# A change to a kernel

A Trainium2 kernel in raw Bass. Each change is traced through the code before it is run; then its result is given, and at the end why.

## The inputs

From the reference program:

~~~python
kernel_name = 'mk_flamingo_gated_d1_seqx_r4_6e7309'
~~~

The reference program's inputs, by name, type and shape:

~~~text
x: float32 [4, 512, 512]
ctx_2048: float32 [4, 512, 512]
mask_BxSx4224_bf0: bool [4, 512, 1056]
g_xattn: float32 [1]
g_ffn: float32 [1]
L0_xattn_wq: float32 [512, 512]
L0_xattn_wk: float32 [512, 512]
L0_xattn_wv: float32 [512, 512]
L0_xattn_wo: float32 [512, 512]
L0_ffn_up_weight: float32 [2048, 512]
L0_ffn_down_weight: float32 [512, 2048]
L0_ffn_up_scale: float32 [2048]
L0_ffn_down_scale: float32 [512]
L0_ffn_output_scale: float32 [1]
~~~

## The kernel

This version passes the check below. Parts that the changes do not touch are left out, as marked.

~~~python
from contextlib import ExitStack
import concourse.bass as bass
from concourse import mybir
F32 = mybir.dt.float32
F32R = mybir.dt.float32r
ALU = mybir.AluOpType
ACT = mybir.ActivationFunctionType
AX = mybir.AxisListType
P = 128
HI, LO = 0, 1
PASSES = ((HI, HI), (HI, LO), (LO, HI))
def gated_block(nc, x, x_turned, ctx_kv, ctx_turned, g_xattn, g_ffn, wk, wq, wv, wo, ffn_w, up_scale, down_scale,
                output_scale, out):
    BATCH, ROWS, DIM = x.shape
    HC = ffn_w.shape[0]
    HG = HC // 2
    RT = ROWS // P
    DC = DIM // P
    KEYS = ctx_kv.shape[1] + ROWS
    KC = KEYS // P
    EPS = 1e-5
    SCALE = float(DIM) ** -0.5
    assert RT == 4 and DC == 4 and KC == 8 and HC == 16 and BATCH == 4
    W_O, W_K, W_Q, W_V = range(4)
    TURNS_BATCH = RT
    TURNS_ALL = RT + TURNS_BATCH * BATCH
    PROJS_FIRST = 2 * DC
    PROJS_BATCH = 4 * 4
    PROJS_ALL = PROJS_FIRST + PROJS_BATCH * (BATCH - 1) + 2 * 4
    SPLIT = {W_K: 0, W_Q: DC, W_V: 2 * DC, W_O: 3 * DC}
    def turn0(b):
        return RT + TURNS_BATCH * b
    def proj0(b):
        return PROJS_FIRST + PROJS_BATCH * b
    row_tiles = "(r p) d -> p r d"
# ... lines 36 to 40 left out
    with ExitStack() as stack:
        def sb(name, shape, dt=F32):
            return stack.enter_context(nc.sbuf_tensor(name, shape, dt))
        def pb(name, shape):
            return stack.enter_context(nc.psum_tensor(name, shape, F32))
        def sem(name):
            return stack.enter_context(nc.semaphore(name))
        A11, A12, A21, A22, S1, S2, S3, S4 = range(8)
        B11, B21, B22, T1, T3, T2, T4 = range(7)
        KB = 1024
        base, _ = nc.bump_sbuf(220 * KB)
        def at(name, kb, shape, dt=F32):
            return nc.alloc_sbuf_tensor_at(name, shape, dt, offset=base + kb * KB)
        rows = at("rows", 0, [P, BATCH * RT, DIM])
# ... lines 55 to 57 left out
        ctx_side = four_x[:, 2]
        new_side = four_x[:, 3]
        probsT = at("probsT", 160, [P, 2, KC, ROWS], F32R)
        probs = at("probs", 192, [P, RT, KEYS])
# ... lines 62 to 72 left out
        HALF = (slice(0, 2 * P), slice(2 * P, 4 * P))
        TOP, BOTTOM = slice(0, 2), slice(2, 4)
# ... lines 75 to 78 left out
        def q_left(i, s):
            if i == S3:
                return s3_op[:, s]
            buf, chunks, cols = {A11: (qT, TOP, 0), A12: (qT, BOTTOM, 0), A22: (qT, BOTTOM, 1), S1: (qT, TOP, 1),
                                 S2: (new_side, TOP, 0), S4: (new_side, TOP, 1)}[i]
            return buf[:, s, chunks, HALF[cols]]
        def t_place(i):
            k = (T1, T2, T3, T4).index(i)
            return slice(2 * k, 2 * k + 2)
        def key_right(i, s):
            if i in (B11, B21):
                return ctx_side[:, s, TOP if i == B11 else BOTTOM, :]
            if i == B22:
                return new_side[:, s, BOTTOM, :]
            return probsT[:, s, t_place(i), :]
        HR = 4
# ... lines 95 to 104 left out
        scaled_all = at("scaled", 200, [P, RT, DIM])
        SQ = 32
        pair_normed = at("pair_normed", 192, [P, RT, DIM])
        pair_squares = at("pair_squares", 200, [P, RT, DIM])
        late_normed = at("late_normed", 200, [P, 2, DIM])
        late_squares = normed
        PAIRS = ((2, 3), (0, 1))
        probs_squares = at("probs_squares", 160, [P, RT, ROWS])
        squares_placed = at("squares_placed", 176, [P, KC, ROWS])
        probs_rows = nc.dram_tensor("probs_rows", (BATCH, ROWS, ROWS), F32).ap()
        probs_rows_v = probs_rows.rearrange("b (c p) q -> b p c q", p=P)
        probs_squares_v = probs_rows.rearrange("b (j n) (t i a) -> b t i n j a", n=SQ, i=P // SQ, a=SQ)
        def placed_part(h):
            first = PAIRS[h][0] * P
            return slice(None), slice(0, RT), slice(first, first + 2 * P)
        def scaled(c, r):
            return normed[:, r, :] if c == 1 else scaled_all[:, r, :]
        def hid1(q):
            return hid1_slots[:, (q + HG) % HC, :]
        def right(i):
            return ops_a[:, i] if i < 4 else ops_b[:, i - 4]
# ... lines 126 to 135 left out
        block_rows = nc.dram_tensor("block_rows", (BATCH, DIM, ROWS), F32).ap()
        block_rows_v = block_rows.rearrange("b (c p) k -> b p c k", p=P)
        squares_v = block_rows.rearrange("b (j a) (r i n) -> b i a r j n", a=SQ, i=P // SQ, n=SQ)
        rows_away = nc.dram_tensor("rows_away", (P, 2 * RT, DIM), F32).ap()
        row_facts = nc.dram_tensor("row_facts", (BATCH - 1, 2, RT, P), F32).ap()
# ... lines 141 to 157 left out
        def wide(r):
            return score[r // 2][:, r % 2, :]
        def turn_bank(n):
            if n < RT:
                return proj[:, n - 2, :] if n >= 2 else turn[:, n, :]
            return turn[:, n % 4, :] if n % 4 < 2 else score[1][:, n % 4 - 2, :]
        def proj_bank(n):
            if n < DC:
                return wide(n)
            i = (n - PROJS_FIRST) % PROJS_BATCH
            return turn[:, i - 6, :] if n >= PROJS_FIRST and i in (6, 7) else proj[:, n % 2, :]
        small_in, ctx_in, out_stored = map(sem, ("small_in", "ctx_in", "out_stored"))
        x0_in = [sem(f"x0_in{i}") for i in range(RT)]
# ... lines 171 to 182 left out
        turned, turn_hi, turn_lo = map(sem, ("turned", "turn_hi", "turn_lo"))
        proj_done, proj_hi, proj_lo, raw_kq = map(sem, ("proj_done", "proj_hi", "proj_lo", "raw_kq"))
# ... lines 185 to 196 left out
            "block_stats_done", "block_moments", "block_eps", "block_rstd_done"))
        block_normed, block_turned = sem("block_normed"), sem("block_turned")
        probs_squared, placed_hi, placed_lo = map(sem, ("probs_squared", "placed_hi", "placed_lo"))
        squares_stored, placed = ([sem(f"{n}{h}") for h in range(2)] for n in ("squares_stored", "placed"))
        squares_out = [sem(f"squares_out{f}") for f in range(BATCH)]
        block_in = [sem(f"block_in{b}") for b in range(BATCH)]
        new_read, half_out = sem("new_read"), sem("half_out")
        x_sums, x_hi, x_ready = map(sem, ("x_sums", "x_hi", "x_ready"))
        up_done, p1_out, up_sums, relu_done = map(sem, ("up_done", "p1_out", "up_sums", "relu_done"))
        hid_hi, hid_ready = sem("hid_hi"), sem("hid_ready")
        down_done, acc_out, acc_scaled, out_ready = map(sem, ("down_done", "acc_out", "acc_scaled", "out_ready"))
        odd_scaled, pool_scaled, pool_out_ready = map(sem, ("odd_scaled", "pool_scaled", "pool_out_ready"))
        last_scaled = sem("last_scaled")
        ones_ready = sem("ones_ready")
        LAST = RT * (BATCH - 1)
        LAST_DOWNS = [(q, r) for r in (0, 1) for q in (HC - 4, HC - 3, HC - 2)] + [(HC - 1, 0), (HC - 1, 1)] + [
            (q, r) for r in (2, 3) for q in (HC - 4, HC - 3, HC - 2, HC - 1)]
        PAIR_END = [(HC - 2, 0), (HC - 2, 1), (HC - 1, 0), (HC - 1, 1), (HC - 2, 2), (HC - 1, 2), (HC - 2, 3), (HC - 1, 3)]
        def accumulated(c, r):
            if c % 2:
                return RT * (HC * c + HC - 1) + r + 1
            return RT * (HC * c + HC - 2) + PAIR_END.index((HC - 1, r)) + 1
        def chunk_down(n):
            c, q = n // HC, n % HC
            if c % 2 == 0 and q == HC - 2:
                return RT * (HC * c + HC - 2) + PAIR_END.index((q, RT - 1)) + 1
            return RT * (n + 1)
        def chunk_of(q):
            return q // 2 + HG * (q % 2)
        def last_down(r):
            return RT * (HC * BATCH - 4) + LAST_DOWNS.index((HC - 1, r)) + 1
        AT_P1, AT_P7, AT_P6, AT_P2, AT_P5, AT_P4, AT_P3 = range(7)
        AT_P17, AT_P16, AT_C22, AT_C21, AT_C12 = range(5)
        X_ORDER = (B11, B21, B22, T1, T3, T2, T4)
        SIGNS = [("down", 0), ("down", 4), ("down", 1), ("down", 5), ("up", 0), ("up", 1)]
        LATE_DOWN = (2, 6, 3, 7)
# ... lines 233 to 235 left out
        OWN_PLACE = [SIGNS.index(("down", i)) for i in LATE_DOWN[1:]]
        MAIN_PLACE = [n for n in range(len(SIGNS)) if n not in OWN_PLACE]
        def signs_at(kind, i):
            return SIGNS.index((kind, i)) + 1
        STORED = 16 * (P // SQ)
        SUM_ORDER = ((T1, T3, T2, T4), (T3, T1, T2, T4))
        def summed(pair, i):
            return 4 * pair + SUM_ORDER[pair].index(i) + 1
        def right_raw(pair, i):
            b_half = raw_x[pair]
            b11, b21, b12, b22 = b_half[:, 0, 0:2, :], b_half[:, 0, 2:4, :], b_half[:, 1, 0:2, :], b_half[:, 1, 2:4, :]
            if pair == 0:
                return {B11: b11, B21: b21, B22: b22, T1: b11, T3: b12, T2: b22, T4: b21}[i]
            return {B11: b11, B21: b21, B22: b22, T1: b12, T3: normed[:, 0:2, :], T2: normed[:, 2:4, :], T4: b21}[i]
        def product_done(g, k):
            return 7 * g + k + 1
        def sum_done(g, k):
            return 5 * g + k + 1
        def x_at(pair, i):
            return 7 * pair + X_ORDER.index(i) + 1
        LAST_POOL, LAST_DVE = 0, (1, 2, 3)
        SCORE_ORDER = (A11, S3, A12, S2, S1, A22, S4)
        SCORE_RIGHT = {A11: B11, S3: T3, A12: B21, S2: T2, S1: T1, A22: T4, S4: B22}
        TILE_ORDER = (2, 3, 0, 1)
        OLD, NEW = 0, 1
        T_SUMS, T_HI, T_LO = (T1, T3, T2, T4), (T1, T3, T2, T4, B22), (T3, T1, T2, T4, B22)
        S_SUMS, S_HI, S_LO = (S3, S2, S4, S1), (A11, S3, A12, S2, S4, S1), (A11, S3, A12, S2, S1, A22, S4)
        def nth(order, b, i):
            return len(order) * b + order.index(i) + 1
        def product_scored(b, i, t):
            return 14 * b + 2 * SCORE_ORDER.index(i) + t + 1
        def score_sum(b, k, t):
            return 10 * b + 2 * k + t + 1
        def kq_out(b, e):
            return 2 * DC * b + e + 1
        def values_out(b, i):
            return 2 * DC * b + i + 1
        def tile_done(b, t):
            return RT * b + TILE_ORDER.index(t) + 1
        def turned_split(b):
            return 2 * b
        def values_split(b):
            return 2 * b + 1
# ... lines 279 to 296 left out
            def store(t):
                sp.wait_ge(out_ready, t + 1)
                sp.dma_start(out_v[:, t, :], rows[:, t, :]).then_inc(out_stored, 16)
# ... lines 300 to 317 left out
            def store_squares(b, squares):
                sp.wait_ge(block_turned, RT * (b + 1))
                for i in range(P // SQ):
                    sp.dma_start(squares_v[b, i], squares[i * SQ:(i + 1) * SQ].rearrange(
                        "a r (j n) -> a r j n", n=SQ)).then_inc(squares_out[b], 16)
            def place_squares(b):
                for h, pair in enumerate(PAIRS):
                    for t in pair:
                        sp.wait_ge(probs_squared, tile_done(b, t))
                        for i in range(P // SQ):
                            sp.dma_start(probs_squares_v[b, t, i], probs_squares[i * SQ:(i + 1) * SQ, t].rearrange(
                                "n (j a) -> n j a", a=SQ)).then_inc(squares_stored[h], 16)
                sp.wait_ge(scored, product_scored(b, A22, 1))
                for h, pair in enumerate(PAIRS):
                    sp.wait_ge(squares_stored[h], 2 * STORED * (b + 1))
                    cols = slice(pair[0] * P, (pair[1] + 1) * P)
                    sp.dma_start(squares_placed[placed_part(h)], probs_rows_v[b][:, :, cols]).then_inc(placed[h], 16)
            def block_rows_back(b):
                sp.wait_ge(squares_out[b], STORED)
                sp.dma_start(raw_x[b // 2][:, b % 2], block_rows_v[b]).then_inc(block_in[b], 16)
            def context_rows(b):
                sp.wait_ge(ctx_ready, turned_split(b) + 1)
                sp.wait_ge(t_sums, nth(T_SUMS, b, T4))
                sp.dma_start(raw_ctx[:, :, :], ctx_v[b]).then_inc(ctx_in, 16)
            def next_rows(b):
                sp.wait_ge(ctx_ready, values_split(b - 1) + 1)
                sp.dma_start(turned_x[:, :, :], x_turned_v[b]).then_inc(turned_x_in, 16)
            def next_facts(b):
                sp.wait_ge(rstd_done, b)
                sp.wait_ge(means_out, b)
                sp.dma_start(row_facts[b - 1].rearrange("s r p -> p s r"), mean_rstd[:, :, :],
                             allow_slow_non_contiguous=True).then_inc(facts_stored, 16)
                sp.wait_ge(facts_stored, 16 * b)
                sp.wait_ge(scored, product_scored(b - 1, S3, 1))
                sp.dma_start(all_facts[:, :, :], row_facts[b - 1:b].rearrange("a s r p -> a s (r p)").broadcast_to(
                    [P, 2, ROWS])).then_inc(facts_in, 16)
# ... lines 354 to 422 left out
        def _(pool):
# ... lines 424 to 430 left out
            def inverse_std(n):
                pool.wait_ge(meanvar_done, RT * n + RT)
                pool.tensor_tensor(var_eps[:, :], mean_var[:, :, 1], eps[:, :], ALU.add).then_inc(eps_done, 1)
                pool.wait_ge(eps_done, RT + n)
                if n >= 2:
                    pool.wait_ge(facts_stored, 16 * (n - 1))
                pool.tensor_tensor(rstd[:, :], var_eps[:, :], minus_half[:, :], ALU.pow).then_inc(rstd_done, 1)
            def block_inverse_std(n):
                pool.wait_ge(block_moments, RT * n + RT)
                pool.tensor_tensor(block_var_eps[:, :], block_mean_var[:, :, 1], eps[:, :], ALU.add
                                   ).then_inc(block_eps, 1)
                pool.wait_ge(block_eps, n + 1)
                pool.tensor_tensor(block_rstd[:, :], block_var_eps[:, :], minus_half[:, :], ALU.pow
                                   ).then_inc(block_rstd_done, 1)
            def first_inverse_std(r):
                pool.wait_ge(eps_done, r + 1)
                pool.tensor_tensor(rstd[:, r:r + 1], var_eps[:, r:r + 1], minus_half[:, r:r + 1], ALU.pow
                                   ).then_inc(first_rstd, 1)
            def weight_low(w, i):
                pool.wait_ge(w_hi, SPLIT[w] + i + 1)
                pool.tensor_tensor(weights[:, w, LO, i, :], raw_of[w][:, i, :], weights[:, w, HI, i, :].bitcast(F32),
                                   ALU.subtract).then_inc(w_ready[w], 1)
            def context_low(n):
                pool.wait_ge(ctx_hi, n + 1)
                pool.tensor_tensor(ctx_side[:, LO], raw_ctx[:, :, :], ctx_side[:, HI].bitcast(F32),
                                   ALU.subtract).then_inc(ctx_ready, 1)
            first_inverse_std(0)
            first_inverse_std(1)
# ... lines 459 to 508 left out
        def _(pe):
            def turn_job(n, tiles):
                if n >= RT:
                    pe.wait_ge(turn_lo, n - 3)
                bank = turn_bank(n)
                for k, tile in enumerate(tiles):
                    last = pe.transpose(bank[:, k * P:(k + 1) * P], tile, ident[:, :])
                last.then_inc(turned, 1)
            def cols(src):
                return [src[:, k * P:(k + 1) * P] for k in range(4)]
            def product(bank, lhs, rhs, start, stop):
                for i, (l, r) in enumerate(PASSES):
                    last = pe.matmul(bank, lhs(l), rhs(r), start=start and i == 0, stop=stop and i == 2)
                return last
            def proj_job(n, terms):
                for i, (lhs, rhs) in enumerate(terms):
                    last = product(proj_bank(n), lhs, rhs, i == 0, i == len(terms) - 1)
                last.then_inc(proj_done, 1)
            def out_of(buf, c, lo, hi):
                return lambda s: buf[:, s, c, lo:hi]
            def feature_major(w, e):
                return [(out_of(weights[:, w], e, c * P, (c + 1) * P), out_of(xT, c, 0, ROWS)) for c in range(DC)]
            def v_terms(r):
                return [(out_of(xT, c, r * P, (r + 1) * P), out_of(weights[:, W_V], c, 0, DIM)) for c in range(DC)]
            def new_terms(e):
                return [(out_of(new_side, r, e * P, (e + 1) * P), out_of(probsT, DC + r, 0, ROWS)) for r in range(RT)]
            def old_terms(e):
                return [(out_of(ctx_side, r, e * P, (e + 1) * P), out_of(probsT, r, 0, ROWS)) for r in range(RT)]
            def score_bank(i, t):
                if i in (A11, A12):
                    return proj[:, t, :]
                return score[0 if i in (S3, A22) else 1][:, t, :]
            def score_product(b, i, t):
                for c in range(2):
                    for k, (l, r) in enumerate(PASSES):
                        last = pe.matmul(score_bank(i, t), q_left(i, l)[:, c, t * P:(t + 1) * P],
                                         key_right(SCORE_RIGHT[i], r)[:, c, :],
                                         start=i in (A11, S3, S2) and c == 0 and k == 0, stop=c == 1 and k == 2,
                                         skip_group_check=True)
                last.then_inc(scored, 1)
            def scores(b):
                pe.wait_ge(ctx_ready, turned_split(b) + 1)
# ... lines 551 to 578 left out
                for t in range(2):
                    pe.wait_ge(score_sums, score_sum(b, AT_C22, t))
                    score_product(b, S4, t)
            def turn_probs(b, i):
                t = TILE_ORDER[i]
                pe.wait_ge(exp_done, tile_done(b, t))
                turn_job(turn0(b) + i, cols(probs[:, t, ROWS:KEYS]))
            def v_jobs(b):
                if b == 0:
                    pe.wait_ge(w_ready[W_V], DC)
                for r in range(RT):
                    if r < 2:
                        pe.wait_ge(score_c11, 2 * b + r + 1)
                    else:
                        pe.wait_ge(proj_lo, values_out(b, r - 2))
                    for i, (lhs, rhs) in enumerate(v_terms(r)):
                        last = product(proj_bank(proj0(b) + r), lhs, rhs, i == 0, i == DC - 1)
                    last.then_inc(proj_done, 1)
                    if r == 1:
                        pe.wait_ge(score_sums, 10 * (b + 1))
                        for i in range(RT):
                            turn_probs(b, i)
            def up_product(g, k, bank, left, i, start, stop):
                for c in range(2):
                    for s in (HI, LO):
                        last = pe.matmul(bank, up_ops[:, g % 2, left, c * P:(c + 1) * P], right(i)[:, s, c, :],
                                         start=start and c == 0 and s == HI, stop=stop and c == 1 and s == LO,
                                         skip_group_check=True)
                last.then_inc(up_done, 1)
            def down(c, q, r):
                n = HC * c + q
                if r == 0:
                    pe.wait_ge(hid_ready, n + 1)
                if q == 0 and c == 0:
                    pe.wait_ge(attended, RT * (BATCH - 1) + r + 1)
                elif q == 0:
                    pe.wait_ge(acc_out if r % 2 else acc_scaled, 2 * (c - 1) + r // 2 + 1)
                for s in (HI, LO):
                    last = pe.matmul(wide(r), hid_split[:, n % HR, s, r * P:(r + 1) * P], down_signs[:, chunk_of(q), :],
                                     start=(q == 0 and s == HI), stop=(q == HC - 1 and s == LO))
                last.then_inc(down_done, 1)
            def down_of_two(c, j):
                return lambda i: down(c, 2 * j + i // RT, i % RT)
            def up_group(pair, j, piece):
# ... lines 623 to 625 left out
                if g == 0:
                    pe.wait_ge(proj_lo, values_out(BATCH - 1, 2 * DC - 1))
                elif g >= 2:
                    pe.wait_ge(relu_done, 4 * (g - 2) + 1)
# ... lines 630 to 663 left out
            def batch(b):
# ... lines 665 to 667 left out
                n = proj0(b)
                pe.wait_ge(turn_lo, turn0(b) + RT)
                for e in range(DC):
                    if e == 1:
                        pe.wait_ge(proj_lo, values_out(b, 3))
                    for i, (lhs, rhs) in enumerate(new_terms(e)):
                        if e == 0:
                            pe.wait_ge(proj_lo, values_out(b, max(i, 2)))
                        last = product(proj_bank(n + DC + e), lhs, rhs, i == 0, False)
                if last_batch:
                    last.then_inc(new_read, 1)
                pe.wait_ge(placed_lo, 2 * b + 2)
                pe.wait_ge(ctx_ready, values_split(b) + 1)
                for e in range(DC):
                    for i, (lhs, rhs) in enumerate(old_terms(e)):
                        last = product(proj_bank(n + DC + e), lhs, rhs, False, i == RT - 1)
                    last.then_inc(proj_done, 1)
                def out_piece(i):
                    c, r = i // RT, i % RT
                    if r == 0:
                        pe.wait_ge(proj_lo, values_out(b, DC + c))
                    if c == 0 and r == 0:
                        pe.wait_ge(score_sums, 10 * (b + 1))
                    last = product(wide(r), out_of(qT, c, r * P, (r + 1) * P),
                                   out_of(weights[:, W_O], c, 0, DIM), c == 0, c == DC - 1)
                    if c == DC - 1:
                        last.then_inc(wo_done, 1)
                    elif last_batch and c == 1 and r == RT - 1:
                        last.then_inc(half_out, 1)
                if b == 0:
                    pe.wait_ge(w_ready[W_O], DC)
# ... lines 699 to 702 left out
                if not last_batch:
                    pe.wait_ge(next_lo, b + 1)
                    for e in range(DC):
                        if e < 2:
                            pe.wait_ge(proj_lo, values_out(b, DC + 2 + e))
                        else:
                            pe.wait_ge(raw_kq, kq_out(b + 1, e - 2))
# ... lines 710 to 713 left out
            def turn_first(r):
                pe.wait_ge(normed_done, r + 1)
                turn_job(r, cols(first_normed[:, r, :]))
            def first_k_half(e, half, one_pass):
                i, (l, r) = one_pass
                cut = slice(half * 2 * P, (half + 1) * 2 * P)
                for c in range(DC):
                    last = pe.matmul(proj_bank(e)[:, cut], weights[:, W_K, l, e, c * P:(c + 1) * P], xT[:, r, c, cut],
                                     start=i == 0 and c == 0, stop=i == 2 and c == DC - 1)
                return last
            def keep_busy(n):
                for _ in range(n):
                    pe.matmul(score[1][:, 1, 0:2 * P], ones[:, 0:P], ones[:, :], start=True, stop=True)
            PASS = list(enumerate(PASSES))
# ... lines 728 to 733 left out
            keep_busy(8)
            pe.wait_ge(turn_hi, 2)
            for e in (0, 1):
                pe.wait_ge(w_hi, e + 1)
# ... lines 738 to 753 left out
            first_k_half(2, 0, PASS[2])
            pe.wait_ge(turn_hi, RT)
            for e in (0, 1, 2):
                first_k_half(e, 1, PASS[0])
# ... lines 758 to 761 left out
            for e in range(DC):
                first_k_half(e, 1, PASS[1])
                first_k_half(e, 1, PASS[2]).then_inc(proj_done, 1)
            for e in range(DC):
                pe.wait_ge(w_ready[W_Q], e + 1)
# ... lines 767 to 789 left out
        def _(act):
            def four(bank):
                return bank.rearrange("p (k n) -> p k n", n=P)
            def weight_high(w, i):
                if w == W_K:
                    act.wait_ge(wk_in[i], 16)
                elif i == 0:
                    act.wait_ge(w_in[w], 16)
                act.activation(weights[:, w, HI, i, :], raw_of[w][:, i, :], ACT.Copy).then_inc(w_hi, 1)
            def context_high(n):
                act.wait_ge(ctx_in, 16 * (n + 1))
                act.activation(ctx_side[:, HI], raw_ctx[:, :, :], ACT.Copy).then_inc(ctx_hi, 1)
            def turn_out(n, dst):
                act.wait_ge(turned, n + 1)
                act.activation(dst, four(turn_bank(n)), ACT.Copy).then_inc(turn_hi, 1)
            def proj_out(n, dst):
                act.wait_ge(proj_done, n + 1)
                act.activation(dst, proj_bank(n), ACT.Copy).then_inc(proj_hi, 1)
            def key_out(b, e):
                n = e if b == 0 else proj0(b - 1) + 8 + e
                act.wait_ge(proj_done, n + 1)
                act.activation(raw_new[:, e, :], proj_bank(n), ACT.Copy).then_inc(raw_kq, 1)
            def query_out(b, e):
                n = DC + e if b == 0 else proj0(b - 1) + 12 + e
                act.wait_ge(proj_done, n + 1)
                act.activation(raw_q[:, e, :], proj_bank(n), ACT.Copy, scale=SCALE).then_inc(raw_kq, 1)
            def t_high(b, i):
                if i == B22:
                    act.wait_ge(raw_kq, kq_out(b, DC - 1))
                    raw = raw_new[:, BOTTOM, :]
                else:
                    act.wait_ge(t_sums, nth(T_SUMS, b, i))
                    raw = raw_t[:, t_place(i), :]
                act.activation(key_right(i, HI), raw, ACT.Copy).then_inc(t_hi, 1)
            def s_high(b, i):
                if i == A11:
                    act.wait_ge(raw_kq, kq_out(b, DC + 1))
                    dst, raw = q_left(A11, HI), raw_a11
                elif i == A12:
                    act.wait_ge(raw_kq, kq_out(b, DC + 3))
                    dst, raw = qT[:, HI, BOTTOM, :], raw_q[:, BOTTOM, :]
                else:
                    act.wait_ge(s_sums, nth(S_SUMS, b, i))
                    dst, raw = q_left(i, HI), {S1: raw_s1, S2: raw_s2, S3: raw_s3, S4: raw_s4}[i]
                act.activation(dst, raw, ACT.Copy).then_inc(s_hi, 1)
            def keys_and_queries(b, e):
                if e < DC:
# ... lines 837 to 850 left out
            def first_products_out(b):
# ... lines 852 to 855 left out
                for t in range(2):
                    act.wait_ge(scored, product_scored(b, A11, t))
                    act.activation(probs[:, t, 512:1024], proj[:, t, :], ACT.Copy).then_inc(score_p1, 1)
                s_high(b, S4)
                s_high(b, S1)
# ... lines 861 to 863 left out
                for t in range(2):
                    act.wait_ge(scored, product_scored(b, A12, t))
                    act.activation(probs[:, t, 0:512], proj[:, t, :], ACT.Copy).then_inc(score_c11, 1)
            def exponentials(b, t):
                act.wait_ge(max_done, tile_done(b, t))
                act.activation(probs[:, t, :], probs[:, t, :], ACT.Exp,
                               bias=neg_max[:, t:t + 1], accum_out=row_sum[:, t:t + 1]).then_inc(exp_done, 1)
            def probs_out(b, i):
                t = TILE_ORDER[i]
                turn_out(turn0(b) + i, probsT[:, HI, RT:KC, t * P:(t + 1) * P])
            def placed_out(b, h):
                act.wait_ge(placed[h], 16 * (b + 1))
                part = placed_part(h)
                if h == 0:
                    act.wait_ge(squares_stored[1], 2 * STORED * (b + 1))
                act.activation(probsT[:, HI][part], squares_placed[part], ACT.Copy).then_inc(placed_hi, 1)
            def take_signs(n):
                kind, i = SIGNS[n]
# ... lines 882 to 884 left out
                    act.wait_ge(signs_in, 16 * (MAIN_PLACE.index(n) + 1))
                if kind == "down":
                    dst = down_signs[:, 2 * i:2 * i + 2, :].rearrange("p j n -> p (j n)")
                else:
                    dst = up_ops[:, i % 2, A11:A22 + 1, :].rearrange("p k n -> p (k n)")
                    if i == 0:
                        act.wait_ge(new_read, 1)
                    if i >= 2:
                        act.wait_ge(up_done, 7 * (i - 1))
                src = raw_late[:, :] if n in OWN_PLACE else raw_w[:, :]
                act.activation(dst, src, ACT.Sign).then_inc(signs_ready, 1)
            def right_high(pair, i):
                if i in (B11, B21):
                    act.wait_ge(block_in[2 * pair], 16)
                elif i == B22:
                    act.wait_ge(block_in[2 * pair + 1], 16)
                else:
                    act.wait_ge(x_sums, summed(pair, i))
                if pair == 1:
                    act.wait_ge(up_done, product_done(HG - 1, AT_P3))
                act.activation(right(i)[:, HI], right_raw(pair, i), ACT.Copy).then_inc(x_hi, 1)
            def rows_out(n, r, dst):
                turn_out(n, dst[:, HI, :, r * P:(r + 1) * P])
            def batch(b):
# ... lines 909 to 952 left out
                for e in range(DC):
                    proj_out(m + 4 + e, qT[:, HI, e, :])
                    if e == 0:
                        act.wait_ge(turned_normed, b + 1)
                        act.activation(xT[:, HI], turned_x[:, :, :], ACT.Copy).then_inc(next_hi, 1)
                context_high(turned_split(b + 1))
                for e in range(2 * DC):
# ... lines 960 to 979 left out
            for b in range(BATCH):
                batch(b)
            def relu(dst, src, j):
                act.activation(dst, src, ACT.Relu, scale=hid_gain[:, j:j + 1]).then_inc(relu_done, 1)
            def hidden_high(c, q):
                n = HC * c + q
                src = hid1(q) if c % 2 else hid0[:, q % HR, :]
                if n >= HR:
                    act.wait_ge(down_done, chunk_down(n - HR))
                act.wait_ge(relu_done, 4 * HG * (c // 2 + 1) if c % 2 else 4 * (HG * (c // 2) + q // 2) + 1 + 2 * (q % 2))
                act.activation(hid_split[:, n % HR, HI, :], src, ACT.Copy).then_inc(hid_hi, 1)
            def accumulator_out(c, r):
                act.wait_ge(down_done, accumulated(c, r))
                if c == 2:
                    act.wait_ge(out_ready, RT)
                act.activation(scaled(c, r), wide(r), ACT.Copy).then_inc(acc_out, 1)
            def relus(pair, j):
                g = HG * pair + j
# ... lines 998 to 1000 left out
                if j == 0 and pair == 1:
                    act.wait_ge(x_ready, 7 * (pair + 1))
                act.activation(p1_copy, proj[:, g % 2, :], ACT.Copy).then_inc(p1_out, 1)
                if g == 0:
                    act.wait_ge(x_ready, 7)
# ... lines 1006 to 1011 left out
                if g == 0:
                    act.wait_ge(half_out, 1)
                hidden_high(2 * pair, 2 * j)
                act.wait_ge(up_sums, sum_done(g, AT_C22))
# ... lines 1016 to 1052 left out
            act.wait_ge(out_ready, RT * (BATCH - 1))
            act.activation(scaled(BATCH - 1, LAST_POOL), wide(LAST_POOL), ACT.Copy).then_inc(acc_out, 1)
        @block.vector
        def _(dve):
            def four(bank):
                return bank.rearrange("p (k n) -> p k n", n=P)
            def turn_out(n, dst):
                dve.wait_ge(turn_hi, n + 1)
                dve.tensor_tensor(dst(LO), four(turn_bank(n)), dst(HI).bitcast(F32), ALU.subtract
                                  ).then_inc(turn_lo, 1)
            def proj_out(b, i, dst):
                dve.wait_ge(proj_hi, values_out(b, i))
                dve.tensor_tensor(dst(LO), proj_bank(proj0(b) + i), dst(HI).bitcast(F32), ALU.subtract
                                  ).then_inc(proj_lo, 1)
            def chunk(buf, c):
                return lambda s: buf[:, s, c, :]
            def part(buf, r):
                return lambda s: buf[:, s, :, r * P:(r + 1) * P]
            def t_sum(b, i):
                b11, b21, b12, b22 = raw_ctx[:, TOP, :], raw_ctx[:, BOTTOM, :], raw_new[:, TOP, :], raw_new[:, BOTTOM, :]
                t1, t2 = raw_t[:, t_place(T1), :], raw_t[:, t_place(T2), :]
                plus, minus = {T1: (b12, b11), T3: (b22, b12), T2: (b22, t1), T4: (b21, t2)}[i]
                if i == T1:
                    dve.wait_ge(ctx_in, 16 * (turned_split(b) + 1))
                    dve.wait_ge(raw_kq, kq_out(b, 1))
                elif i == T3:
                    dve.wait_ge(raw_kq, kq_out(b, 3))
                else:
                    dve.wait_ge(t_sums, nth(T_SUMS, b, T1 if i == T2 else T2))
                dve.tensor_tensor(raw_t[:, t_place(i), :], plus, minus, ALU.subtract).then_inc(t_sums, 1)
            def t_low(b, i):
                raw = raw_new[:, BOTTOM, :] if i == B22 else raw_t[:, t_place(i), :]
                dve.wait_ge(t_hi, nth(T_HI, b, i))
                dve.tensor_tensor(key_right(i, LO), raw, key_right(i, HI).bitcast(F32), ALU.subtract).then_inc(t_ready, 1)
            def s_sum(b, i):
                dst, one, op, two = {S3: (raw_s3, raw_a11, ALU.subtract, raw_a21),
# ... lines 1089 to 1097 left out
                elif i == S4:
                    dve.wait_ge(s_sums, nth(S_SUMS, b, S2))
                dve.tensor_tensor(dst, one, two, op).then_inc(s_sums, 1)
            def s_low(b, i):
                raw = {A11: raw_a11, A12: raw_a12, A22: raw_a22, S1: raw_s1, S2: raw_s2, S3: raw_s3, S4: raw_s4}[i]
                dve.wait_ge(s_hi, nth(S_HI, b, A12 if i == A22 else i))
                dve.tensor_tensor(q_left(i, LO), raw, q_left(i, HI).bitcast(F32), ALU.subtract).then_inc(s_ready, 1)
            def sum_scores(b, k, t):
                side = {AT_P17: NEW, AT_P16: OLD, AT_C22: NEW, AT_C21: OLD, AT_C12: NEW}[k]
# ... lines 1107 to 1118 left out
                dve.wait_ge(scored, product_scored(b, last_product, t))
                dve.tensor_tensor(dst, bank, plus, ALU.add).then_inc(score_sums, 1)
            def maxima(b, t):
                if t < 2:
                    dve.wait_ge(score_c11, 2 * b + t + 1)
                    dve.wait_ge(score_sums, score_sum(b, AT_C12, t))
                else:
                    dve.wait_ge(score_sums, score_sum(b, AT_C21, t - 2))
                dve.reduce_max(neg_max[:, t:t + 1], probs[:, t, :], AX.X, negate=True).then_inc(max_done, 1)
            def probs_out(b, i):
                t = TILE_ORDER[i]
                turn_out(turn0(b) + i, lambda s: probsT[:, s, RT:KC, t * P:(t + 1) * P])
            def square_probs(b, t):
                dve.wait_ge(exp_done, tile_done(b, t))
                if t == TILE_ORDER[0]:
                    dve.wait_ge(scored, product_scored(b, S1, 1))
                dve.transpose(probs_squares[:, t, :], probs[:, t, 0:ROWS]).then_inc(probs_squared, 1)
            def placed_low(b, h):
                dve.wait_ge(placed_hi, 2 * b + h + 1)
                part = placed_part(h)
                dve.tensor_tensor(probsT[:, LO][part], squares_placed[part], probsT[:, HI][part].bitcast(F32),
                                  ALU.subtract).then_inc(placed_lo, 1)
            def keys(b):
                t_sum(b, T1)
                t_sum(b, T3)
                t_sum(b, T2)
                t_sum(b, T4)
                t_low(b, T3)
# ... lines 1147 to 1166 left out
            def norm_stats(tile0, tiles=RT):
                for t in range(tile0, tile0 + tiles):
                    dve.bn_stats(stats[:, t % RT, :], rows[:, t, :]).then_inc(stats_done, 1)
            def norm_moments(n):
                dve.wait_ge(stats_done, RT * n + RT)
                for r in range(RT):
                    dve.bn_aggr(mean_var[:, r, :], stats[:, r, :]).then_inc(meanvar_done, 1)
            def norm_turned(b):
                dve.wait_ge(facts_in, 16 * b)
                dve.wait_ge(turned_x_in, 16 * b)
                dve.tensor_tensor(turned_x[:, :, :], turned_x[:, :, :],
                                  all_facts[:, 0:1, :].broadcast_to([P, DC, ROWS]), ALU.subtract).then_inc(centred, 1)
                dve.wait_ge(centred, b)
                dve.tensor_tensor(turned_x[:, :, :], turned_x[:, :, :],
                                  all_facts[:, 1:2, :].broadcast_to([P, DC, ROWS]), ALU.mult).then_inc(turned_normed, 1)
            def next_rows_low(b):
                dve.wait_ge(next_hi, b)
                dve.tensor_tensor(xT[:, LO], turned_x[:, :, :], xT[:, HI].bitcast(F32), ALU.subtract
                                  ).then_inc(next_lo, 1)
            def means(n):
                dve.wait_ge(meanvar_done, RT * n + RT)
                if n >= 2:
                    dve.wait_ge(facts_stored, 16 * (n - 1))
                dve.tensor_copy(mean_rstd[:, 0, :], mean_var[:, :, 0]).then_inc(means_out, 1)
            def block_row_stats(f, tiles=RT):
                for t in range(f, f + tiles):
                    dve.bn_stats(block_stats[:, t % RT, :], rows[:, t, :]).then_inc(block_stats_done, 1)
            def block_row_moments(n):
                dve.wait_ge(block_stats_done, RT * n + RT)
                for r in range(RT):
                    dve.bn_aggr(block_mean_var[:, r, :], block_stats[:, r, :]).then_inc(block_moments, 1)
            def turn_squares(f, tile_normed, squares):
                dve.wait_ge(block_rstd_done, f // RT + 1)
                dve.tensor_scalar(tile_normed, rows[:, f, :], block_mean_var[:, f % RT, 0:1],
                                  block_rstd[:, f % RT:f % RT + 1], ALU.subtract, ALU.mult).then_inc(block_normed, 1)
                dve.wait_ge(block_normed, f + 1)
                dve.transpose(squares, tile_normed).then_inc(block_turned, 1)
            def turn_pair_squares(b):
                dve.wait_ge(turned, turn0(b + 1) + TURNS_BATCH)
                for r in range(RT):
                    turn_squares(RT * b + r, pair_normed[:, r, :], pair_squares[:, r, :])
            def turn_late_squares(f):
                if f == 3 * RT:
                    dve.wait_ge(squares_out[2], STORED)
                turn_squares(f, late_normed[:, f % 2, :], late_squares[:, f % RT, :])
            def right_sum(pair, i):
# ... lines 1213 to 1225 left out
                elif i == T4:
                    dve.wait_ge(x_sums, summed(pair, T2))
                    dve.wait_ge(x_ready, x_at(pair, B21))
                dve.tensor_tensor(right_raw(pair, i), plus, minus, ALU.subtract).then_inc(x_sums, 1)
            def right_low(pair, i):
                dve.wait_ge(x_hi, x_at(pair, i))
                dve.tensor_tensor(right(i)[:, LO], right_raw(pair, i), right(i)[:, HI].bitcast(F32), ALU.subtract
                                  ).then_inc(x_ready, 1)
            def attend(b, r):
                dve.wait_ge(wo_done, RT * b + r + 1)
                if r == 0:
                    dve.wait_ge(rowgain_done, b + 1)
                mine = rows[:, RT * b + r, :]
                dve.scalar_tensor_tensor(mine, wide(r), row_gain[:, r:r + 1], mine, ALU.mult, ALU.add
                                         ).then_inc(attended, 1)
# ... lines 1241 to 1323 left out
            def first_stats(r):
                dve.wait_ge(x0_in[r], 16)
                dve.bn_stats(stats[:, r, :], rows[:, r, :]).then_inc(stats_done, 1)
                dve.wait_ge(stats_done, r + 1)
                dve.bn_aggr(mean_var[:, r, :], stats[:, r, :]).then_inc(meanvar_done, 1)
                dve.wait_ge(meanvar_done, r + 1)
                dve.tensor_scalar(var_eps[:, r:r + 1], mean_var[:, r, 1:2], EPS, None, ALU.add).then_inc(eps_done, 1)
            def first_weight_low(w, i):
                dve.wait_ge(w_hi, SPLIT[w] + i + 1)
                dve.tensor_tensor(weights[:, w, LO, i, :], raw_of[w][:, i, :], weights[:, w, HI, i, :].bitcast(F32),
                                  ALU.subtract).then_inc(w_ready[w], 1)
            def first_norm(r):
                dve.wait_ge(first_rstd, r + 1)
                dve.tensor_scalar(first_normed[:, r, :], rows[:, r, :], mean_var[:, r, 0:1], rstd[:, r:r + 1],
                                  ALU.subtract, ALU.mult).then_inc(normed_done, 1)
# ... lines 1339 to 1370 left out
            def hidden_low(c, q):
                n = HC * c + q
                src = hid1(q) if c % 2 else hid0[:, q % HR, :]
                dve.wait_ge(hid_hi, n + 1)
                dve.tensor_tensor(hid_split[:, n % HR, LO, :], src, hid_split[:, n % HR, HI, :].bitcast(F32),
                                  ALU.subtract).then_inc(hid_ready, 1)
            def scale_even(c, r):
                dve.wait_ge(down_done, accumulated(c, r))
                dve.tensor_tensor(scaled(c, r), wide(r), out_gain[:, :], ALU.mult).then_inc(acc_scaled, 1)
# ... lines 1380 to 1409 left out
            def scale_odd(c, r):
                dve.wait_ge(acc_out, 2 * c + r // 2 + 1)
                dve.tensor_tensor(scaled(c, r), scaled(c, r), out_gain[:, :], ALU.mult).then_inc(odd_scaled, 1)
            def add_rows(c, r, scaled_sem):
                dve.wait_ge(scaled_sem, 2 * c + r // 2 + 1)
                if c < 2:
                    dve.wait_ge(rows_back, 16)
                mine = rows[:, RT * c + r, :]
                dve.tensor_tensor(mine, mine, scaled(c, r), ALU.add).then_inc(out_ready, 1)
# ... lines 1419 to 1489 left out
    def given(name):
        return _np.ascontiguousarray(inputs[name])
    def by_columns(w):
        d = w.shape[0] // p
        return _np.ascontiguousarray(w.reshape(d, p, d, p).transpose(3, 0, 2, 1))
# ... lines 1495 to 1514 left out
def kernel(**inputs):
# ... lines 1516 to 1520 left out
    for name, a in laid_out(inputs).items():
        arrays[f"in_{name}"] = a
        args.append(nc.dram_tensor(f"in_{name}", a.shape, _mybir.dt.from_np(a.dtype), kind="ExternalInput").ap())
    shape = inputs['x'].shape
    args.append(nc.dram_tensor("result", tuple(shape), _mybir.dt.float32, kind="ExternalOutput").ap())
# ... lines 1526 to 1529 left out
~~~

## The check

Each version is built for the chip and then run in the instruction-level simulator with its race detector on. The run must end, and the outputs must be finite and agree with the reference within bounds. A version can fail by a data race, a semaphore race, a deadlock, NaN or inf, wrong values, a read of memory that it has not written, or a refusal by the build. The simulator fills memory that was never written with NaN and refuses most reads of bytes that still belong to an earlier tile.

## Change 1, to the kernel above

~~~diff
--- before.py
+++ after.py
@@ -108,15 +108,16 @@
         pair_squares = at("pair_squares", 200, [P, RT, DIM])
         late_normed = at("late_normed", 200, [P, 2, DIM])
         late_squares = normed
+        FAR = RT + 1
         PAIRS = ((2, 3), (0, 1))
-        probs_squares = at("probs_squares", 160, [P, RT, ROWS])
+        probs_squares = at("probs_squares", 160, [P, RT, FAR * P])
         squares_placed = at("squares_placed", 176, [P, KC, ROWS])
-        probs_rows = nc.dram_tensor("probs_rows", (BATCH, ROWS, ROWS), F32).ap()
+        probs_rows = nc.dram_tensor("probs_rows", (BATCH, FAR * P, ROWS), F32).ap()
         probs_rows_v = probs_rows.rearrange("b (c p) q -> b p c q", p=P)
         probs_squares_v = probs_rows.rearrange("b (j n) (t i a) -> b t i n j a", n=SQ, i=P // SQ, a=SQ)
         def placed_part(h):
             first = PAIRS[h][0] * P
-            return slice(None), slice(0, RT), slice(first, first + 2 * P)
+            return slice(None), slice(0, FAR), slice(first, first + 2 * P)
         def scaled(c, r):
             return normed[:, r, :] if c == 1 else scaled_all[:, r, :]
         def hid1(q):
@@ -161,6 +162,8 @@
             if n < RT:
                 return proj[:, n - 2, :] if n >= 2 else turn[:, n, :]
             return turn[:, n % 4, :] if n % 4 < 2 else score[1][:, n % 4 - 2, :]
+        def turned_cols(n):
+            return 4 * P if n < RT else KEYS - FAR * P
         def proj_bank(n):
             if n < DC:
                 return wide(n)
@@ -515,7 +518,7 @@
                     last = pe.transpose(bank[:, k * P:(k + 1) * P], tile, ident[:, :])
                 last.then_inc(turned, 1)
             def cols(src):
-                return [src[:, k * P:(k + 1) * P] for k in range(4)]
+                return [src[:, k * P:(k + 1) * P] for k in range(src.shape[1] // P)]
             def product(bank, lhs, rhs, start, stop):
                 for i, (l, r) in enumerate(PASSES):
                     last = pe.matmul(bank, lhs(l), rhs(r), start=start and i == 0, stop=stop and i == 2)
@@ -531,9 +534,12 @@
             def v_terms(r):
                 return [(out_of(xT, c, r * P, (r + 1) * P), out_of(weights[:, W_V], c, 0, DIM)) for c in range(DC)]
             def new_terms(e):
-                return [(out_of(new_side, r, e * P, (e + 1) * P), out_of(probsT, DC + r, 0, ROWS)) for r in range(RT)]
+                return [(out_of(new_side, r, e * P, (e + 1) * P), out_of(probsT, RT + r, 0, ROWS))
+                        for r in range(FAR - RT, RT)]
             def old_terms(e):
-                return [(out_of(ctx_side, r, e * P, (e + 1) * P), out_of(probsT, r, 0, ROWS)) for r in range(RT)]
+                side = [(ctx_side, r) for r in range(RT)] + [(new_side, r) for r in range(FAR - RT)]
+                return [(out_of(buf, r, e * P, (e + 1) * P), out_of(probsT, k, 0, ROWS))
+                        for k, (buf, r) in enumerate(side)]
             def score_bank(i, t):
                 if i in (A11, A12):
                     return proj[:, t, :]
@@ -582,7 +588,7 @@
             def turn_probs(b, i):
                 t = TILE_ORDER[i]
                 pe.wait_ge(exp_done, tile_done(b, t))
-                turn_job(turn0(b) + i, cols(probs[:, t, ROWS:KEYS]))
+                turn_job(turn0(b) + i, cols(probs[:, t, FAR * P:KEYS]))
             def v_jobs(b):
                 if b == 0:
                     pe.wait_ge(w_ready[W_V], DC)
@@ -672,16 +678,16 @@
                         pe.wait_ge(proj_lo, values_out(b, 3))
                     for i, (lhs, rhs) in enumerate(new_terms(e)):
                         if e == 0:
-                            pe.wait_ge(proj_lo, values_out(b, max(i, 2)))
+                            pe.wait_ge(proj_lo, values_out(b, max(i + FAR - RT, 2)))
                         last = product(proj_bank(n + DC + e), lhs, rhs, i == 0, False)
-                if last_batch:
-                    last.then_inc(new_read, 1)
                 pe.wait_ge(placed_lo, 2 * b + 2)
                 pe.wait_ge(ctx_ready, values_split(b) + 1)
                 for e in range(DC):
                     for i, (lhs, rhs) in enumerate(old_terms(e)):
-                        last = product(proj_bank(n + DC + e), lhs, rhs, False, i == RT - 1)
+                        last = product(proj_bank(n + DC + e), lhs, rhs, False, i == FAR - 1)
                     last.then_inc(proj_done, 1)
+                if last_batch:
+                    pe.nop().then_inc(new_read, 1)
                 def out_piece(i):
                     c, r = i // RT, i % RT
                     if r == 0:
@@ -801,7 +807,7 @@
                 act.activation(ctx_side[:, HI], raw_ctx[:, :, :], ACT.Copy).then_inc(ctx_hi, 1)
             def turn_out(n, dst):
                 act.wait_ge(turned, n + 1)
-                act.activation(dst, four(turn_bank(n)), ACT.Copy).then_inc(turn_hi, 1)
+                act.activation(dst, four(turn_bank(n)[:, 0:turned_cols(n)]), ACT.Copy).then_inc(turn_hi, 1)
             def proj_out(n, dst):
                 act.wait_ge(proj_done, n + 1)
                 act.activation(dst, proj_bank(n), ACT.Copy).then_inc(proj_hi, 1)
@@ -870,7 +876,7 @@
                                bias=neg_max[:, t:t + 1], accum_out=row_sum[:, t:t + 1]).then_inc(exp_done, 1)
             def probs_out(b, i):
                 t = TILE_ORDER[i]
-                turn_out(turn0(b) + i, probsT[:, HI, RT:KC, t * P:(t + 1) * P])
+                turn_out(turn0(b) + i, probsT[:, HI, FAR:KC, t * P:(t + 1) * P])
             def placed_out(b, h):
                 act.wait_ge(placed[h], 16 * (b + 1))
                 part = placed_part(h)
@@ -1058,7 +1064,7 @@
                 return bank.rearrange("p (k n) -> p k n", n=P)
             def turn_out(n, dst):
                 dve.wait_ge(turn_hi, n + 1)
-                dve.tensor_tensor(dst(LO), four(turn_bank(n)), dst(HI).bitcast(F32), ALU.subtract
+                dve.tensor_tensor(dst(LO), four(turn_bank(n)[:, 0:turned_cols(n)]), dst(HI).bitcast(F32), ALU.subtract
                                   ).then_inc(turn_lo, 1)
             def proj_out(b, i, dst):
                 dve.wait_ge(proj_hi, values_out(b, i))
@@ -1127,12 +1133,12 @@
                 dve.reduce_max(neg_max[:, t:t + 1], probs[:, t, :], AX.X, negate=True).then_inc(max_done, 1)
             def probs_out(b, i):
                 t = TILE_ORDER[i]
-                turn_out(turn0(b) + i, lambda s: probsT[:, s, RT:KC, t * P:(t + 1) * P])
+                turn_out(turn0(b) + i, lambda s: probsT[:, s, FAR:KC, t * P:(t + 1) * P])
             def square_probs(b, t):
                 dve.wait_ge(exp_done, tile_done(b, t))
                 if t == TILE_ORDER[0]:
                     dve.wait_ge(scored, product_scored(b, S1, 1))
-                dve.transpose(probs_squares[:, t, :], probs[:, t, 0:ROWS]).then_inc(probs_squared, 1)
+                dve.transpose(probs_squares[:, t, :], probs[:, t, 0:FAR * P]).then_inc(probs_squared, 1)
             def placed_low(b, h):
                 dve.wait_ge(placed_hi, 2 * b + h + 1)
                 part = placed_part(h)
~~~

### Trace

1. Hunks in order.
- Layout: `FAR` = 5. `probs_squares` becomes [P,4,640] at 160, `probs_rows` becomes (4,640,512), and `placed_part` covers chunks 0..4.
- `turned_cols(n)`: 512 for n < 4, else 1024-640 = 384.
- `cols`: takes its count from the shape.
- `new_terms`: r = 1..3 with probsT chunks 5..7. `old_terms`: ctx_side 0..3 plus new_side 0, with chunks 0..4.
- `turn_probs`: transposes columns 640:1024.
- PE batch: value waits shifted by one, stop at i == 4, and `new_read` moved from the last new-side matmul to a `pe.nop()` after the old-side groups.
- ACT and DVE `turn_out`/`probs_out`: 384 columns, chunks 5:8.
- `square_probs`: transposes columns 0:640.

2. Space. `probsT` is 2*8*512*4 = 32768 bytes, 160..192 KB, with HI at 160..176 and LO at 176..192. `probs_squares` is 4*640*4 = 10240 bytes, 160..170, so it now also covers HI chunk 4 (168..170). `squares_placed` keeps 176..192 and uses 176..186. No new SBUF is taken. Each DRAM batch slab grows to 640*512 elements.

3. Does `probs_squares` overwrite a live score operand? `t_place` puts T1 in chunks 0-1, T2 in 2-3, T3 in 4-5, T4 in 6-7. The new bytes hold half of T3 HI. T3 is read by S3, second in `SCORE_ORDER`. The write first waits `product_scored(b, S1, 1)` = 14b+10, past S3 (14b+4), S2 and S1. PE matmuls complete in program order, so T3 is free. For LO chunk 4, the placing DMA waits for A22, later still. Closed.

4. Do turned probabilities collide with chunk 4? ACT and DVE write `probsT[:, s, FAR:KC, ...]`, chunks 5..7, at 170..176 and 186..192. `probs_squares` ends at exactly 170 and the placed data at 186. Disjoint.

5. DMA shapes. "(j n)" with n = 32 gives j = 20. The destination is [32,20,32], and the source 32x640 splits into "n (j a)" = [32,20,32]. The count of DMAs is still 4 per tile, so 64 per tile and 2*64 = 128 per pair and batch, matching `2 * STORED`. The return view is [128,5,256], equal to `squares_placed[:, 0:5, pair cols]`. Rows 0..639 are all written: 20 blocks of 32, from all four partition bands. The DVE transpose has 128 and 640, both multiples of 32. Nothing is unwritten.

6. `placed_out` writes HI chunks 0..4 over `probs_squares`. For h = 0 it waits `squares_stored[1]` at 128(b+1) as well as `placed[0]`, which itself follows `squares_stored[0]`. All storing reads are finished before the overwrite. `placed_low` then subtracts in place over the same elements after `placed_hi`. Closed.

7. Transposes. `cols(first_normed[:, r, :])` still gives 4 tiles and `cols(probs[:, t, 640:1024])` gives 3. For n = 4 and 19, `turned_cols` gives 384, so `four` yields k = 3, matching chunks 5,6,7. Column 384 onward of the bank is not read. For n = 0..3 it stays 4. Legal.

8. Products. Key chunk 4+r pairs with new value chunk r: 5,6,7 with 1,2,3 in the new part, and 4 with new_side 0 in the old part. Per output 3+5 = 8 chunks, as before. Start is on i = 0 of the new part, stop on i = 4 of the old. The e = 0 waits are `values_out(b, 2)`, 2, 3: at b = 0 counts 3,3,4, covering value chunks 1,2,3 and chunk 0. Banks are proj 0, proj 1, turn 0, turn 1, one open group each. The sum is complete.

9. Next batch writes. Chunk 4 and new_side chunk 0 are now read later. `t_high(b+1, T3)` follows `t_sums`, which needs `kq_out(b+1, 3)`, whose projection PE issues and completes after the old part. S2 into new_side TOP comes later. Closed for b = 0..2.

10. Last batch, `new_read`. ACT `take_signs` for ("up", 0) does `act.wait_ge(new_read, 1)` and then writes `up_ops[:, 0, A11:A22+1]` by Sign. That wait exists because those bytes belong to value storage read by PE. Formerly the increment sat on the last matmul of the new part: a completion. Now it is `pe.nop().then_inc(new_read, 1)`.

11. Does the nop follow the matmuls' completion? The Trainium skill's PSUM page says a nop is executed by the sequencer, which waits only for earlier instructions to be dispatched, and that an increment on a trailing nop is not a completion signal. Immediately before it, e = 3 issues 15 matmuls, the last three reading new_side chunk 0 columns 384..511, HI and LO. The final one increments `proj_done`, and PE does not wait on it before the nop. So `new_read` can reach 1 while those reads are queued in the 64-deep engine queue. Nothing printed in `take_signs` waits for `proj_done`.

12. Could ACT be ordered otherwise? If `take_signs` for ("up", 0) came after `proj_out(m + 4 + 3, ...)` on ACT, `proj_done` would cover the reads. The place of that call and the address of `up_ops` are left out. A separate `new_read` would be needless in that position, which points to an earlier one.

13. Could it deadlock? PE reaches the nop only after `placed_lo` 2b+2 = 8 and `ctx_ready` 8, both fed by ACT `placed_out` and `context_high`. If the sign call precedes either on ACT, ACT waits for the nop and PE for ACT. The order is left out, so this stays possible and no more.

14. Weighing. Layout, DMA counts, shapes and accumulation hold. The weak place is the nop increment: the ACT Sign write against the last value matmuls' reads, unordered by any printed line. A hang ranks second. A pass would need the omitted ACT order, a disjoint `up_ops` or a nop treated as completion. The forecast is a data race.

Verdict before the run: it fails with a data race (chance of passing: 38 in 100).

### Result

The version read memory that it had not written, or went out of bounds.

~~~text
RuntimeError: Attempt to read data for sbuf tensor four_x_51 (id: 8) accessed memory that's potentially conflicting with
  - up_ops_70 (line 53, 
~~~

## Trying a fix

Step 11 names the fault: `new_read` on `pe.nop()` lets Sign write `up_ops_70` before queued matmuls read `four_x_51` (`new_side` chunk 0). The message is cut after "line 53". Repair must signal completion: issue `new_side` first and increment on its last `e == DC - 1` matmul, leaving `proj_done` its own.

~~~diff
--- before.py
+++ after.py
@@ -538,7 +538,6 @@
                         for r in range(FAR - RT, RT)]
             def old_terms(e):
-                side = [(ctx_side, r) for r in range(RT)] + [(new_side, r) for r in range(FAR - RT)]
-                return [(out_of(buf, r, e * P, (e + 1) * P), out_of(probsT, k, 0, ROWS))
-                        for k, (buf, r) in enumerate(side)]
+                side = [(new_side, r, RT + r) for r in range(FAR - RT)] + [(ctx_side, r, r) for r in range(RT)]
+                return [(out_of(buf, r, e * P, (e + 1) * P), out_of(probsT, k, 0, ROWS)) for buf, r, k in side]
             def score_bank(i, t):
                 if i in (A11, A12):
@@ -686,7 +685,7 @@
                     for i, (lhs, rhs) in enumerate(old_terms(e)):
                         last = product(proj_bank(n + DC + e), lhs, rhs, False, i == FAR - 1)
+                        if last_batch and e == DC - 1 and i == FAR - RT - 1:
+                            last.then_inc(new_read, 1)
                     last.then_inc(proj_done, 1)
-                if last_batch:
-                    pe.nop().then_inc(new_read, 1)
                 def out_piece(i):
                     c, r = i // RT, i % RT
~~~

The increment now completes with the last matmul that reads `new_side`, and every earlier PE read completes before it. Key chunk 4 stays paired with value chunk 0, five terms remain, and `stop` still falls on the fifth. `proj_done` keeps its count. The remaining risk is a left-out write that relied on the earlier read of chunk 0, or an ACT wait cycle; the observed `up_ops` write makes the cycle unlikely. Chance of passing: 82 in 100.

The patched version passed the check.

The run confirms that `new_read` on a completing matmul clears the refusal and ends without a hang; it was not run on a chip. It cures the fault without extra order: with e = 3 the increment sits on the third of 15 matmuls, so twelve `ctx_side` matmuls may overlap the Sign. In the passing original all old-part `ctx_side` matmuls also came after the `new_read` increment, so they needed no such guard there either; the placements themselves are left out. The old part's summation order changes, and `new_read` still comes behind `placed_lo`. No other nop increment is printed.

## Why change 1 failed

The PSUM page of the Trainium skill, which step 11 cites, decides the case: an update attached to an engine instruction fires on its completion, while a nop's increment follows dispatch only. TensorE matmuls complete in program order, so one increment on the last matmul that reads a buffer covers the earlier ones. Before the change, `last.then_inc(new_read, 1)` on the last new-side matmul protected the bytes. By that page a chip would be exposed to the same early write and could multiply by signs instead of values (not run).

The trace in hindsight. Steps 10 and 11 reached the cause. The miss is in step 14, which forecast a data race without asking how the check reports an unordered overwrite between two differently named tensors on the same bytes. The check lists reads that the simulator refuses next to data races, as a failure of their own. That made a refused read a rival forecast, though printed code alone does not fix which report comes first.

Step 12 inferred an early ACT position from the existence of `new_read`; this was a hint, not proof.

Step 13's possible hang does not occur in the patched version. Its `new_read` increment still lies behind `placed_lo` 8 and `ctx_ready` 8, the wait in `take_signs` is unchanged, and the run ended. The counts 14b+10, 128(b+1), 15 and 3+5 = 8 hold on recount.

To carry over. When a change moves a "buffer free" signal to follow newly added matmul reads, check that the increment fires on completion of the last reading matmul: on that matmul, on a later matmul or on a drain, and not on a nop that PE reaches with no wait for that matmul and no drain before it. If the waiting writer uses another tensor name over the same bytes, weigh a refused read as well as a reported race.
